# A change to a kernel

A Trainium2 kernel in Tile. Each change is traced through the code before it is run; then its result is given, and at the end why.

## The inputs

The reference program's inputs, by name, type and shape:

~~~text
x: float32 [32, 512, 512]
adj: float32 [32, 512, 512]
L0_gnn_Wq: float32 [512, 512]
L0_gnn_bq: float32 [512]
L0_gnn_Wk: float32 [512, 512]
L0_gnn_bk: float32 [512]
L0_gnn_Wv: float32 [512, 512]
L0_gnn_bv: float32 [512]
L0_gnn_Wo: float32 [512, 512]
L0_gnn_bo: float32 [512]
L0_gnn_gamma: float32 [512]
L0_gnn_beta: float32 [512]
L1_gnn_fc_w: float32 [512, 512]
L1_gnn_fc_b: float32 [512]
L1_gnn_q_w: float32 [1, 512]
L1_gnn_q_b: float32 [1]
L1_gnn_k_w: float32 [1, 512]
L1_gnn_k_b: float32 [1]
~~~

## The kernel

This version passes the check below.

~~~python
from contextlib import ExitStack
import concourse.bass as bass
import concourse.tile as tile
from concourse import mybir
from concourse.bass import ts
from concourse.masks import make_identity
from concourse._compat import with_exitstack
FP = mybir.dt.float32
I32 = mybir.dt.int32
AF = mybir.ActivationFunctionType
ALU = mybir.AluOpType
AX = mybir.AxisListType
PE = mybir.EngineType.PE
P = 128
HEADS = 8
LN_EPS = 1e-5
ADJ_MIN = 1e-8
NEG_INF = -1e9
LEAKY_SLOPE = 0.01
SUM_MIN, SUM_MAX = 1e-17, 1e17
@with_exitstack
def kernel_body(
    ctx: ExitStack,
    tc: tile.TileContext,
    x: bass.AP,
    adj: bass.AP,
    wqT: bass.AP,
    wkT: bass.AP,
    wvT: bass.AP,
    woT: bass.AP,
    fcT: bass.AP,
    bq: bass.AP,
    bk: bass.AP,
    bv: bass.AP,
    bo: bass.AP,
    gamma: bass.AP,
    beta: bass.AP,
    fc_b: bass.AP,
    q_w: bass.AP,
    k_w: bass.AP,
    q_b: bass.AP,
    k_b: bass.AP,
    out: bass.AP,
):
    nc = tc.nc
    B, N, D = x.shape
    DK = D // HEADS
    NC = N // P
    DC = D // P
    NPAIR = HEADS // 2
    SCALE = 1.0 / (DK ** 0.5)
    assert 2 * DK == P and N == 512 and D == 512
    const = ctx.enter_context(tc.tile_pool(name="const", bufs=1))
    nc.scalar.preload_act_table_set("natural_log_exp_and_others")
    ident = const.tile([P, P], FP, name="ident")
    make_identity(nc, ident)
    ones = const.tile([P, P], FP, name="ones")
    nc.gpsimd.memset(ones, 1.0)
    eps = const.tile([P, 1], FP, name="eps")
    nc.gpsimd.memset(eps, LN_EPS)
    seen = const.tile([P, 2 * B + 1], FP, name="seen")
    def load_weight(w, name):
        w_sb = const.tile([P, DC, D], FP, name=name)
        nc.sync.dma_start(out=w_sb, in_=w.rearrange("(c p) o -> p c o", p=P))
        return w_sb
    def load_row(pool, v, name):
        v_sb = pool.tile([P, v.shape[0]], FP, name=name)
        nc.sync.dma_start(out=v_sb, in_=v.partition_broadcast(P))
        return v_sb
    def load_col(pool, v, name):
        v_sb = pool.tile([P, DC], FP, name=name)
        nc.sync.dma_start(out=v_sb, in_=v)
        return v_sb
    def load_b(dst, src):
        nc.sync.dma_start(out=dst, in_=src.rearrange("(c p) d -> p c d", p=P))
    BL = 32
    def load_blocks(dst, src):
        for j in range(P // BL):
            nc.sync.dma_start(
                out=dst[j * BL : (j + 1) * BL, :, :].rearrange("r t (m f) -> r t m f", f=BL),
                in_=src.rearrange("(m r) (t j f) -> j r t m f", r=BL, j=P // BL, f=BL)[j],
            )
    def spread_blocks(dst, src):
        for i in range(P // BL):
            for j in range(P // BL):
                nc.sync.dma_start(
                    out=dst[j * BL : (j + 1) * BL, i, :].rearrange("r (m f) -> r m f", f=BL),
                    in_=src[i * BL : (i + 1) * BL, :, :].rearrange(
                        "r c (t q f) -> q r (c t) f", q=P // BL, f=BL)[j],
                )
    K = {}
    def load_first_constants():
        K["wq"] = load_weight(wqT, "wq")
        K["bq"] = load_col(const, bq, "bq")
        nc.vector.tensor_scalar_mul(K["bq"], K["bq"], SCALE)
        K["wk"] = load_weight(wkT, "wk")
        K["bk"] = load_col(const, bk, "bk")
        K["wv"] = load_weight(wvT, "wv")
    def load_constants():
        K["wo"] = load_weight(woT, "wo")
        K["fc"] = load_weight(fcT, "fc")
        K["bo"] = load_row(const, bo, "bo")
        K["gamma"] = load_row(const, gamma, "gamma")
        K["cc"] = load_row(const, beta, "cc")
        K["q0"] = load_row(const, q_b, "q0")
        K["k0"] = load_row(const, k_b, "k0")
        for name in ("uq", "uk"):
            K[name] = const.tile([P, D], FP, name=name)
    def fold_units(psum, scratch):
        rows, more = scratch
        fcb, qw, kw, junk = (rows[:, i, :] for i in range(4))
        diag = [more[:, 0, :], more[:, 1, :]]
        bvc, gc, bc, part0, part1, col0, col1 = (
            more[:, 2, 4 * i : 4 * i + 4] for i in range(7)
        )
        extra = more[:, 2, 32:34]
        for row, vec in ((fcb, fc_b), (qw, q_w), (kw, k_w)):
            nc.sync.dma_start(out=row, in_=vec.partition_broadcast(P))
        with nc.allow_non_contiguous_dma("three vectors"):
            for col, vec in ((bvc, bv), (gc, gamma), (bc, beta)):
                nc.sync.dma_start(out=col, in_=vec.rearrange("(c p) -> p c", p=P))
        def row_times(col, w, name):
            ps = psum.tile([P, D], FP, tag="m", name=f"ps_{name}")
            for c in range(DC):
                nc.tensor.matmul(
                    ps, col[:, c : c + 1].to_broadcast([P, P]), w[:, c, :],
                    start=(c == 0), stop=(c == DC - 1),
                )
            return ps
        vectors = (
            (qw, col0, part0, diag[0], "uq", K["q0"]),
            (kw, col1, part1, diag[1], "uk", K["k0"]),
        )
        def bias():
            nc.vector.tensor_add(K["bo"], K["bo"], row_times(bvc, K["wo"], "bvwo"))
            for w, col, _, _, _, _ in vectors:
                for c in range(DC):
                    nc.vector.scalar_tensor_tensor(
                        junk, K["fc"][:, c, :], 1.0, w, ALU.mult, ALU.mult,
                        accum_out=col[:, c : c + 1],
                    )
        def offset():
            nc.vector.tensor_add(K["cc"], K["cc"], row_times(bc, K["fc"], "bfc"))
            nc.vector.tensor_add(K["cc"], K["cc"], fcb)
            for w, col, part, dg, _, b0 in vectors:
                nc.vector.tensor_mul(part, col, bc)
                nc.vector.scalar_tensor_tensor(
                    junk, fcb, 1.0, w, ALU.mult, ALU.mult, accum_out=extra[:, 1:2]
                )
                nc.vector.tensor_add(b0, b0, extra[:, 1:2])
                nc.vector.tensor_mul(col, col, gc)
                for c in range(DC):
                    nc.vector.tensor_scalar_mul(dg[:, ts(c, P)], ident, col[:, c : c + 1])
            for c in range(DC):
                nc.vector.tensor_scalar_mul(
                    K["fc"][:, c, :], K["fc"][:, c, :], gc[:, c : c + 1]
                )
        def spread():
            for _, _, part, dg, name, b0 in vectors:
                ps = psum.tile([P, D], FP, tag="m", name=f"ps_{name}")
                nc.tensor.matmul(ps, ones, dg, start=True, stop=True)
                nc.vector.tensor_copy(K[name], ps)
                ps = psum.tile([P, D], FP, tag="m", name=f"ps_{name}_part")
                nc.tensor.matmul(ps[:, :DC], ones, part, start=True, stop=True)
                nc.vector.tensor_reduce(extra[:, 0:1], ps[:, :DC], AX.X, ALU.add)
                nc.vector.tensor_add(b0, b0, extra[:, 0:1])
        return [bias, offset, spread]
    def transpose_units(src, dst, psum, evict, name):
        units = []
        for i in range(4):
            def unit(i=i):
                pt = psum.tile([P, 512], FP, tag="m", name=f"pt_{name}_{i}")
                for c in range(4):
                    nc.tensor.transpose(pt[:, ts(c, P)], src[:, c, ts(i, P)], ident)
                evict(dst[:, i, :], pt)
            units.append(unit)
        return units
    def product(ps, lhs, rhs):
        for i in range(4):
            nc.tensor.matmul(ps, lhs(i), rhs(i), start=(i == 0), stop=(i == 3))
    def v_units(s, psum, name):
        def unit(c):
            pv = psum.tile([P, D], FP, tag="m", name=f"pv_{name}_{c}")
            product(pv, lambda i: s["xT"][:, i, ts(c, P)], lambda i: K["wv"][:, i, :])
            nc.scalar.copy(s["v"][:, c, :], pv)
        return [lambda c=c: unit(c) for c in range(NC)]
    def qk_units(s, p, qT, kT, psum, name):
        def unit(w, b, to, scale, what):
            ps = psum.tile([P, N], FP, tag="m", name=f"p{what}_{name}_{p}")
            product(ps, lambda i: w[:, i, ts(p, P)], lambda i: s["xT"][:, i, :])
            nc.scalar.activation(to, ps, AF.Identity, bias=b[:, p : p + 1], scale=scale)
        return [
            lambda: unit(K["wq"], K["bq"], qT, SCALE, "q"),
            lambda: unit(K["wk"], K["bk"], kT, 1.0, "k"),
        ]
    def wo_units(s, psum, small, name):
        s["mv"] = small.tile([P, NC, 2], FP, tag="mv", name=f"mv_{name}")
        def unit(c):
            n = s["n"][:, c, :]
            pw = psum.tile([P, D], FP, tag="m", name=f"pw_{name}_{c}")
            product(pw, lambda i: s["oT"][i][:, ts(c, P)], lambda i: K["wo"][:, i, :])
            nc.vector.tensor_add(n, pw, n)
            st = small.tile([P, 6], FP, tag="st", name=f"st_{name}_{c}")
            nc.vector.bn_stats(st, n)
            nc.vector.bn_aggr(s["mv"][:, c, :], st)
        return [lambda c=c: unit(c) for c in range(NC)]
    def normalise(s, small, work, name):
        mean, var = s["mv"][:, :, 0], s["mv"][:, :, 1]
        rstd = small.tile([P, NC], FP, tag="rstd", name=f"rstd_{name}")
        t = small.tile([P, NC], FP, tag="rt", name=f"rt_{name}")
        nc.scalar.activation(rstd, var, AF.Ln, bias=eps)
        nc.scalar.activation(rstd, rstd, AF.Exp, scale=-0.5)
        nc.vector.tensor_mul(t, rstd, rstd)
        nc.vector.scalar_tensor_tensor(t, var, LN_EPS, t, ALU.add, ALU.mult)
        nc.vector.tensor_scalar(t, t, -0.5, 1.5, ALU.mult, ALU.add)
        nc.vector.tensor_mul(rstd, rstd, t)
        s["q"] = small.tile([P, NC], FP, tag="q", name=f"q_{name}")
        s["k"] = small.tile([P, NC], FP, tag="k", name=f"k_{name}")
        for c in range(NC):
            n = s["n"][:, c, :]
            nc.vector.tensor_scalar(
                n, n, mean[:, c : c + 1], rstd[:, c : c + 1], ALU.subtract, ALU.mult
            )
            for u, to in ((K["uk"], s["k"]), (K["uq"], s["q"])):
                junk = work.tile([P, D], FP, tag="junk", name=f"junk_{name}_{c}")
                nc.vector.scalar_tensor_tensor(
                    junk, n, 1.0, u, ALU.mult, ALU.mult, accum_out=to[:, c : c + 1]
                )
        nc.vector.tensor_scalar_add(s["k"], s["k"], K["k0"])
        nc.vector.tensor_scalar_add(s["q"], s["q"], K["q0"])
    def spread_k(s, work, dram, name):
        d = dram.tile([NC, P], FP, tag="dk", name=f"dk_{name}")
        with nc.allow_non_contiguous_dma("one column per tile of rows"):
            nc.sync.dma_start(out=d.rearrange("c p -> p c"), in_=s["k"])
        s["kb"] = work.tile([P, NC, P], FP, tag="kb", name=f"kb_{name}")
        nc.sync.dma_start(
            out=s["kb"], in_=d.unsqueeze(0).to_broadcast([P, NC, P])
        )
    def weigh(s, small, name):
        kb = s["kb"].rearrange("p c m -> p (c m)")
        e = s["e"]
        nc.vector.tensor_scalar(e, e, 1.0, -NEG_INF, ALU.subtract, ALU.mult)
        s["r"] = small.tile([P, NC], FP, tag="r", name=f"r_{name}")
        for c in range(NC):
            ec = e[:, c, :]
            nc.vector.scalar_tensor_tensor(ec, kb, s["q"][:, c : c + 1], ec, ALU.add, ALU.add)
            nc.vector.scalar_tensor_tensor(ec, ec, LEAKY_SLOPE, ec, ALU.mult, ALU.max)
            nm = small.tile([P, 1], FP, tag="nm", name=f"nm_{name}_{c}")
            nc.vector.tensor_reduce(nm, ec, AX.X, ALU.max, negate=True)
            nc.scalar.activation(ec, ec, AF.Exp, bias=nm, accum_out=s["r"][:, c : c + 1])
        nc.vector.reciprocal(s["r"], s["r"])
    def residual(s):
        def over(row):
            return row.unsqueeze(1).to_broadcast([P, NC, D])
        nc.vector.tensor_mul(s["yb"], s["n"], over(K["gamma"]))
        nc.vector.tensor_add(s["yb"], s["yb"], over(K["cc"]))
    def z_units(s, psum, name):
        def unit(d):
            pz = psum.tile([P, N], FP, tag="m", name=f"pz_{name}_{d}")
            product(pz, lambda i: s["n"][:, i, ts(d, P)], lambda i: s["eT"][:, i, :])
            nc.scalar.copy(s["zT"][:, d, :], pz)
        return [lambda d=d: unit(d) for d in range(DC)]
    def out_units(s, dst, psum, work, name):
        def unit(c):
            pg = psum.tile([P, D], FP, tag="m", name=f"pg_{name}_{c}")
            product(pg, lambda i: s["zT"][:, i, ts(c, P)], lambda i: K["fc"][:, i, :])
            o = work.tile([P, D], FP, tag="o", name=f"o_{name}_{c}", bufs=2)
            nc.scalar.activation(o, pg, AF.Copy, scale=s["r"][:, c : c + 1])
            nc.vector.tensor_add(o, o, s["yb"][:, c, :])
            nc.sync.dma_start(out=dst[ts(c, P), :], in_=o)
        return [lambda c=c: unit(c) for c in range(NC)]
    def fast(ctx):
        io = ctx.enter_context(tc.tile_pool(name="io", bufs=1))
        act = ctx.enter_context(tc.tile_pool(name="act", bufs=1))
        small = ctx.enter_context(tc.tile_pool(name="small", bufs=4))
        ps_s = ctx.enter_context(tc.tile_pool(name="ps_s", bufs=2, space=bass.MemoryType.PSUM))
        ps_o = ctx.enter_context(tc.tile_pool(name="ps_o", bufs=1, space=bass.MemoryType.PSUM))
        ps_m = ctx.enter_context(tc.tile_pool(name="ps_m", bufs=3, space=bass.MemoryType.PSUM))
        dram = ctx.enter_context(tc.tile_pool(name="dram", bufs=2, space=bass.MemoryType.DRAM))
        S = [dict() for _ in range(B)]
        def load_x(b):
            s = S[b]
            if b == 0:
                s["n"] = act.tile([P, NC, D], FP, tag="n", name=f"n_{b}")
                load_b(s["n"], x[b])
            else:
                s["x"] = io.tile([P, DC, N], FP, tag="x", name=f"x_{b}")
                load_blocks(s["x"], x[b])
        def load_a(b):
            s = S[b]
            s["a"] = io.tile([P, NC, N], FP, tag="a", name=f"a_{b}")
            load_blocks(s["a"], adj[b])
        def load_again(b):
            s = S[b]
            if b == B - 1:
                s["n"] = io.tile([P, NC, D], FP, tag="x", name=f"n_{b}")
            elif b > 0:
                s["n"] = act.tile([P, NC, D], FP, tag="n", name=f"n_{b}")
            if b > 0:
                load_b(s["n"], x[b])
            if b < B - 1:
                s["e"] = act.tile([P, NC, N], FP, tag="L1", name=f"e_{b}", bufs=2)
                load_b(s["e"], adj[b])
            for c in range(NC):
                nc.gpsimd.tensor_add(s["n"][:, c, :], s["n"][:, c, :], K["bo"])
        def load_last_e():
            s = S[B - 1]
            s["e"] = io.tile([P, NC, N], FP, tag="a", name=f"e_{B - 1}")
            load_b(s["e"], adj[B - 1])
        def transposes(dst, src):
            return [
                lambda c=c: nc.vector.transpose(dst[:, c, :], src[:, c, :]) for c in range(4)
            ]
        def xT(b):
            s = S[b]
            s["xT"] = act.tile([P, DC, N], FP, tag="xT", name=f"xT_{b}")
            if b == 0:
                return transpose_units(s["n"], s["xT"], ps_m, nc.scalar.copy, f"x_{b}")
            return transposes(s["xT"], s["x"])
        def cT(b):
            s = S[b]
            s["cT"] = act.tile([P, NC, N], FP, tag="cT", name=f"cT_{b}", bufs=2)
            return transposes(s["cT"], s["a"])
        def v(b):
            s = S[b]
            s["v"] = act.tile([P, NC, D], FP, tag="v", name=f"v_{b}", bufs=2)
            return v_units(s, ps_m, b)
        def qk(b, p):
            s = S[b]
            s["qT", p] = act.tile([P, N], FP, tag="qT", name=f"qT_{b}_{p}", bufs=2)
            s["kT", p] = act.tile([P, N], FP, tag="kT", name=f"kT_{b}_{p}", bufs=2)
            return qk_units(s, p, s["qT", p], s["kT", p], ps_m, b)
        def score(b, p, kc):
            s = S[b]
            sc = ps_s.tile([P, 2, N], FP, tag="s", name=f"sc_{b}_{p}_{kc}")
            for j in range(2):
                rows = slice(j * DK, (j + 1) * DK)
                nc.tensor.matmul(
                    sc[:, j, :], s["kT", p][rows, ts(kc, P)], s["qT", p][rows, :],
                    start=True, stop=True,
                )
            at = act.tile([P, 2, N], FP, tag="at", name=f"at_{b}_{p}_{kc}", bufs=6)
            nc.scalar.activation(at, sc, AF.Exp)
            nc.vector.scalar_tensor_tensor(
                at, s["cT"][:, kc, :].unsqueeze(1).to_broadcast([P, 2, N]), ADJ_MIN, at,
                ALU.max, ALU.mult,
            )
            s["at", p, kc] = at
        def first_sum(b, p):
            s = S[b]
            s["as", p] = act.tile([P, 2, N], FP, tag="as", name=f"as_{b}_{p}", bufs=2)
            nc.vector.tensor_add(s["as", p], s["at", p, 0], s["at", p, 1])
        def last_sums(b, p):
            s = S[b]
            for kc in range(2, NC):
                nc.vector.tensor_add(s["as", p], s["as", p], s["at", p, kc])
        def values(b, p):
            s = S[b]
            s.setdefault("oT", [None] * NPAIR)
            def part(half):
                if half == 0:
                    s["po", p] = ps_o.tile([P, N], FP, tag="po", name=f"po_{b}_{p}")
                for kc in (2 * half, 2 * half + 1):
                    for j in range(2):
                        h = 2 * p + j
                        nc.tensor.matmul(
                            s["po", p][j * DK : (j + 1) * DK, :],
                            s["v"][:, kc, h * DK : (h + 1) * DK],
                            s["at", p, kc][:, j, :],
                            start=(kc == 0), stop=(kc == NC - 1),
                        )
                if half == 1:
                    s["oT"][p] = act.tile([P, N], FP, tag="oT", name=f"oT_{b}_{p}", bufs=6)
                    nc.scalar.copy(s["oT"][p], s["po", p])
            return [lambda: part(0), lambda: part(1)]
        def divide(b, p):
            s = S[b]
            ps = ps_m.tile([P, N], FP, tag="m", name=f"ps_{b}_{p}")
            for h in range(4):
                nc.tensor.matmul(
                    ps[h * BL : (h + 1) * BL, :], ones[:, :BL], s["as", p + h // 2][:, h % 2, :],
                    start=True, stop=True,
                )
            r = act.tile([P, N], FP, tag="r", name=f"r_{b}_{p}", bufs=1)
            nc.scalar.copy(r, ps)
            m = 4 * N // P
            d0 = dram.tile([4, N], FP, tag="d0", name=f"d0_{b}_{p}")
            nc.sync.dma_start(out=d0, in_=r.rearrange("(h r) n -> h r n", r=BL)[:, 0, :])
            c = small.tile([P, 2, m], FP, tag="c", name=f"c_{b}_{p}")
            nc.sync.dma_start(out=c[:, 0, :], in_=d0.rearrange("h (a m) -> (h a) m", m=m))
            i = 2 * b + p // 2
            nc.vector.tensor_scalar(c[:, 1, :], c[:, 0, :], SUM_MAX, None, ALU.is_le)
            nc.vector.scalar_tensor_tensor(
                c[:, 1, :], c[:, 0, :], SUM_MIN, c[:, 1, :], ALU.is_ge, ALU.mult,
                accum_out=seen[:, i : i + 1],
            )
            nc.vector.reciprocal(c[:, 0, :], c[:, 0, :])
            d1 = dram.tile([P, m], FP, tag="d1", name=f"d1_{b}_{p}")
            nc.sync.dma_start(out=d1, in_=c[:, 0, :])
            s["R", p] = act.tile([P, 2, N], FP, tag="R", name=f"R_{b}_{p}")
            d1 = d1.rearrange("(k j a) m -> j k (a m)", k=2, j=2)
            for j in range(2):
                nc.sync.dma_start(
                    out=s["R", p][j * DK : (j + 1) * DK, :, :],
                    in_=d1[j].unsqueeze(0).to_broadcast([DK, 2, N]),
                )
        def scale(b, p):
            s = S[b]
            for k in range(2):
                oT = s["oT"][p + k]
                nc.vector.tensor_mul(oT, oT, s["R", p][:, k, :])
        def divide_here(b, p):
            s = S[b]
            ps = ps_m.tile([P, N], FP, tag="m", name=f"ps_{b}_{p}")
            for j in range(2):
                nc.tensor.matmul(
                    ps[j * DK : (j + 1) * DK, :], ones[:, :DK], s["as", p][:, j, :],
                    start=True, stop=True,
                )
            i = 2 * B - 1 + p % 2
            r = act.tile([P, N], FP, tag="r", name=f"rs_{b}_{p}", bufs=1)
            R = act.tile([P, 2, N], FP, tag="R", name=f"t_{b}_{p}")
            t, junk = R[:, 0, :], R[:, 1, :]
            nc.scalar.activation(r, ps, AF.Ln)
            nc.scalar.activation(r, r, AF.Exp, scale=-1.0)
            nc.vector.tensor_mul(t, ps, r)
            nc.vector.scalar_tensor_tensor(
                junk, ps, SUM_MAX, t, ALU.is_le, ALU.mult, accum_out=seen[:, i : i + 1]
            )
            nc.vector.scalar_tensor_tensor(t, t, 2.0, r, ALU.subtract, ALU.mult)
            oT = s["oT"][p]
            nc.vector.scalar_tensor_tensor(oT, oT, -1.0, t, ALU.mult, ALU.mult)
        def z(b):
            s = S[b]
            s["zT"] = act.tile([P, DC, N], FP, tag="L1", name=f"zT_{b}", bufs=2)
            return z_units(s, ps_m, b)
        def eT(b):
            s = S[b]
            s["eT"] = act.tile([P, NC, N], FP, tag="L1", name=f"eT_{b}", bufs=2)
            if b == B - 1:
                return transpose_units(s["e"], s["eT"], ps_m, nc.scalar.copy, f"e_{b}")
            eP = s["eP"].rearrange("p q (c t f) -> p t c q f", c=NC, f=BL)
            return [lambda t=t: nc.vector.transpose(
                s["eT"][:, t, :].rearrange("p (c q f) -> p c q f", c=NC, f=BL), eP[:, t]
            ) for t in range(NC)]
        def find_range():
            low = const.tile([P, 2], FP, name="low")
            g = seen[:, : 2 * B - 1]
            nc.vector.tensor_scalar(g, g, 4 * N // P - 0.5, None, ALU.is_ge)
            nc.vector.tensor_reduce(low[:, 0:1], g, AX.X, ALU.min)
            t = seen[:, 2 * B - 1 :]
            nc.vector.tensor_scalar_add(t, t, -float(N))
            nc.vector.tensor_mul(t, t, t)
            nc.vector.tensor_scalar(t, t, 0.25, None, ALU.is_le)
            nc.vector.tensor_reduce(low[:, 1:2], t, AX.X, ALU.min)
            pf = ps_m.tile([P, 512], FP, tag="m", name="pf")
            nc.tensor.transpose(pf[:2, :P], low, ident)
            least = const.tile([2, 1], FP, name="least")
            nc.vector.tensor_reduce(least, pf[:2, :P], AX.X, ALU.min)
            one = ps_m.tile([P, 512], FP, tag="m", name="one")
            nc.tensor.transpose(one[:1, :2], least, ident[:2, :2])
            bad = const.tile([1, 1], FP, name="bad")
            nc.vector.tensor_reduce(bad, one[:1, :2], AX.X, ALU.min)
            flag = const.tile([1, 1], I32, name="flag")
            nc.vector.tensor_scalar(flag, bad, -1.0, 1.0, ALU.mult, ALU.add)
            return flag
        def slot(b, p):
            nonlocal rest
            last, nxt = b - 1, b + 1
            def between(long, short):
                n, m, units = len(long), len(short), []
                for i, u in enumerate(long):
                    units.append(u)
                    units += short[i * m // n : (i + 1) * m // n]
                return units
            behind = None
            if p == 0:
                one = []
                if last >= 0:
                    one = values(last, 3) + [lambda: divide(last, 2)]
                    behind = lambda: scale(last, 2)
                two = qk(b, 1)
                three = []
                if b >= 2:
                    two = between(two, eT(b - 2))
                    three = z(b - 2)
            if p == 1:
                one = values(b, 0)
                two = qk(b, 2)
                three = wo_units(S[last], ps_m, small, last) if last >= 0 else [bias]
            if p == 2:
                if last >= 0:
                    normalise(S[last], small, act, last)
                    spread_k(S[last], act, dram, last)
                one = values(b, 1) + [lambda: divide(b, 0)]
                behind = lambda: scale(b, 0)
                two = qk(b, 3)
                three = []
                if b >= 2:
                    three = out_units(S[b - 2], out[b - 2], ps_m, act, b - 2)
                if nxt < B:
                    three = between(three, xT(nxt)) if three else xT(nxt)
                if b == 0:
                    three = [offset] + three
                if b == B - 1 and b >= 2:
                    three, rest = three[:2], three[2:]
            if p == 3:
                one = values(b, 2)
                if b == B - 1:
                    one = one + [lambda: divide_here(b, 2)]
                two = qk(nxt, 0) if nxt < B else []
                if last >= 0:
                    two = two[:1] + [lambda: layer1(last)] + two[1:]
                if b == 0:
                    two = two + [spread]
                if b == B - 1 and b >= 2:
                    two = rest + two
                if nxt < B:
                    two = between(two, cT(nxt))
                three = v(nxt) if nxt < B else []
            for kc in (0, 1):
                score(b, p, kc)
            for u in one:
                u()
            for kc in (2, 3):
                score(b, p, kc)
            for u in two[:1]:
                u()
            first_sum(b, p)
            for u in two[1:]:
                u()
            if behind:
                behind()
            for u in three:
                u()
            last_sums(b, p)
        def layer1(b):
            s = S[b]
            weigh(s, small, b)
            if b < B - 1:
                s["eP"] = io.tile([P, NC, N], FP, tag="a", name=f"eP_{b}")
                spread_blocks(s["eP"], s["e"])
            s["yb"] = act.tile([P, NC, D], FP, tag="yb", name=f"yb_{b}")
            residual(s)
        load_x(0)
        load_first_constants()
        load_a(0)
        load_constants()
        for u in xT(0) + qk(0, 0) + v(0) + cT(0):
            u()
        bias, offset, spread = fold_units(
            ps_m,
            (
                act.tile([P, 4, 512], FP, tag="L1", name="fold_rows", bufs=2),
                act.tile([P, 4, 512], FP, tag="yb", name="fold_more"),
            ),
        )
        rest = []
        for b in range(B):
            for p in range(NPAIR):
                if p == 0 and b + 1 < B:
                    load_x(b + 1)
                if p == 1 and b + 1 < B:
                    load_a(b + 1)
                if p == 1 and b >= 1:
                    load_again(b - 1)
                slot(b, p)
        last = B - 1
        load_again(last)
        for u in values(last, 3) + [lambda: divide_here(last, 3)]:
            u()
        for u in wo_units(S[last], ps_m, small, last):
            u()
        normalise(S[last], small, act, last)
        spread_k(S[last], act, dram, last)
        if last >= 1:
            for u in eT(last - 1) + [load_last_e] + z(last - 1):
                u()
        layer1(last)
        if last >= 1:
            for u in out_units(S[last - 1], out[last - 1], ps_m, act, last - 1):
                u()
        for u in eT(last):
            u()
        flag = find_range()
        for u in z(last) + out_units(S[last], out[last], ps_m, act, last):
            u()
        return flag
    def general(ctx, b):
        act = ctx.enter_context(tc.tile_pool(name="g_act", bufs=1))
        small = ctx.enter_context(tc.tile_pool(name="g_small", bufs=2))
        ps_s = ctx.enter_context(tc.tile_pool(name="g_ps_s", bufs=1, space=bass.MemoryType.PSUM))
        ps_m = ctx.enter_context(tc.tile_pool(name="g_ps_m", bufs=2, space=bass.MemoryType.PSUM))
        dram = ctx.enter_context(tc.tile_pool(name="g_dram", bufs=1, space=bass.MemoryType.DRAM))
        def tile3(name):
            return act.tile([P, 4, 512], FP, name=f"g_{name}")
        def of(t):
            return t[bass.ds(b, 1)].rearrange("o n d -> (o n) d")
        s = {k: tile3(k) for k in ("n", "a", "e", "xT", "v", "yb", "eT", "zT")}
        load_b(s["n"], of(x))
        load_b(s["a"], of(adj))
        load_b(s["e"], of(adj))
        units = transpose_units(s["n"], s["xT"], ps_m, nc.scalar.copy, "gx")
        units += v_units(s, ps_m, "g")
        for u in units:
            u()
        for c in range(NC):
            nc.gpsimd.tensor_add(s["n"][:, c, :], s["n"][:, c, :], K["bo"])
        s["oT"] = []
        for p in range(NPAIR):
            qT = act.tile([P, N], FP, tag="qT", name=f"g_qT_{p}")
            kT = act.tile([P, N], FP, tag="kT", name=f"g_kT_{p}")
            for u in qk_units(s, p, qT, kT, ps_m, "g"):
                u()
            att = act.tile([P, 2, NC, N], FP, tag="att", name=f"g_att_{p}")
            for c in range(NC):
                sc = ps_s.tile([P, 2, N], FP, tag="s", name=f"g_sc_{p}_{c}")
                for j in range(2):
                    rows = slice(j * DK, (j + 1) * DK)
                    nc.tensor.matmul(
                        sc[:, j, :], qT[rows, ts(c, P)], kT[rows, :], start=True, stop=True
                    )
                nmax = small.tile([P, 2], FP, tag="nmax", name=f"g_nmax_{p}_{c}")
                nc.vector.tensor_reduce(nmax, sc, AX.X, ALU.max, negate=True)
                rsum = small.tile([P, 2], FP, tag="rsum", name=f"g_rsum_{p}_{c}")
                for j in range(2):
                    at = att[:, j, c, :]
                    nc.scalar.activation(at, sc[:, j, :], AF.Exp, bias=nmax[:, j : j + 1])
                    nc.vector.scalar_tensor_tensor(
                        at, s["a"][:, c, :], ADJ_MIN, at, ALU.max, ALU.mult,
                        accum_out=rsum[:, j : j + 1],
                    )
                nc.vector.reciprocal(rsum, rsum)
                for j in range(2):
                    at = att[:, j, c, :]
                    nc.vector.tensor_scalar_mul(at, at, rsum[:, j : j + 1])
            po = ps_m.tile([P, N], FP, tag="po", name=f"g_po_{p}", bufs=1)
            for j in range(2):
                for kc in range(NC):
                    pt = ps_m.tile([P, N], FP, tag="m", name=f"g_pa_{p}_{j}_{kc}")
                    for c in range(NC):
                        nc.tensor.transpose(pt[:, ts(c, P)], att[:, j, c, ts(kc, P)], ident)
                    atT = act.tile([P, N], FP, tag="atT", name=f"g_atT_{p}_{j}_{kc}", bufs=2)
                    nc.scalar.copy(atT, pt)
                    h = 2 * p + j
                    nc.tensor.matmul(
                        po[j * DK : (j + 1) * DK, :], s["v"][:, kc, h * DK : (h + 1) * DK], atT,
                        start=(kc == 0), stop=(kc == NC - 1),
                    )
            oT = act.tile([P, N], FP, tag="oT", name=f"g_oT_{p}", bufs=NPAIR)
            nc.vector.tensor_copy(oT, po)
            s["oT"].append(oT)
        for u in wo_units(s, ps_m, small, "g"):
            u()
        normalise(s, small, act, "g")
        spread_k(s, act, dram, "g")
        weigh(s, small, "g")
        residual(s)
        units = transpose_units(s["e"], s["eT"], ps_m, nc.scalar.copy, "ge")
        units += z_units(s, ps_m, "g") + out_units(s, of(out), ps_m, act, "g")
        for u in units:
            u()
    with ExitStack() as inner, tc.manual_schedule(engines={PE}):
        flag = fast(inner)
    again = nc.values_load(flag[0:1, 0:1], min_val=0, max_val=1,
                           skip_runtime_bounds_check_because="it is 0 or 1 by its making")
    with tc.If(again > 0):
        with tc.For_i(0, B, 1) as b, ExitStack() as inner:
            general(inner, b)
def kernel(**inputs):
    import numpy as _np
    import concourse.bacc as _bacc
    import concourse.tile as _tile
    from concourse import mybir as _mybir
    from concourse.bass_utils import run_bass_kernel_spmd as _run
    g = {name: _np.asarray(a) for name, a in inputs.items()}
    d = g["x"].shape[-1]
    laid = {
        "x": g["x"],
        "adj": g["adj"],
        "wqT": g["L0_gnn_Wq"].T,
        "wkT": g["L0_gnn_Wk"].T,
        "wvT": g["L0_gnn_Wv"].T,
        "woT": g["L0_gnn_Wo"].T,
        "fcT": g["L1_gnn_fc_w"].T,
        "bq": g["L0_gnn_bq"].reshape(d // P, P).T,
        "bk": g["L0_gnn_bk"].reshape(d // P, P).T,
        "bv": g["L0_gnn_bv"],
        "bo": g["L0_gnn_bo"],
        "gamma": g["L0_gnn_gamma"],
        "beta": g["L0_gnn_beta"],
        "fc_b": g["L1_gnn_fc_b"],
        "q_w": g["L1_gnn_q_w"].reshape(d),
        "k_w": g["L1_gnn_k_w"].reshape(d),
        "q_b": g["L1_gnn_q_b"],
        "k_b": g["L1_gnn_k_b"],
    }
    nc = _bacc.Bacc("TRN2", target_bir_lowering=False, num_devices=1)
    arrays, args = {}, []
    for name, a in laid.items():
        a = _np.ascontiguousarray(a)
        arrays[f"in_{name}_dram"] = a
        args.append(nc.dram_tensor(f"in_{name}_dram", a.shape, _mybir.dt.from_np(a.dtype), kind="ExternalInput").ap())
    args.append(nc.dram_tensor("out_0_dram", g["x"].shape, FP, kind="ExternalOutput").ap())
    with _tile.TileContext(nc) as tc:
        kernel_body(tc, *args)
    r = _run(nc, [arrays], core_ids=[0])
    return r.results[0]["out_0_dram"]
~~~

## The check

Each version is built for the chip and then run in the instruction-level simulator with its race detector on. The run must end, and the outputs must be finite and agree with the reference within bounds. A version can fail by a data race, a semaphore race, a deadlock, NaN or inf, wrong values, a read of memory that it has not written, or a refusal by the build. The simulator fills memory that was never written with NaN and refuses most reads of bytes that still belong to an earlier tile. Tile gives a tile its slot at its first write; tiles of one tag take their slots in the order in which the code first writes them, while other ready work may be reordered; a deadlock over slots is found when the kernel is built.

## Change 1, to the kernel above

~~~diff
--- before.py
+++ after.py
@@ -11,6 +11,7 @@
 ALU = mybir.AluOpType
 AX = mybir.AxisListType
 PE = mybir.EngineType.PE
+DVE = mybir.EngineType.DVE
 P = 128
 HEADS = 8
 LN_EPS = 1e-5
@@ -49,7 +50,7 @@
     DC = D // P
     NPAIR = HEADS // 2
     SCALE = 1.0 / (DK ** 0.5)
-    assert 2 * DK == P and N == 512 and D == 512
+    assert 2 * DK == P and N == 512 and D == 512 and B >= 2
     const = ctx.enter_context(tc.tile_pool(name="const", bufs=1))
     nc.scalar.preload_act_table_set("natural_log_exp_and_others")
     ident = const.tile([P, P], FP, name="ident")
@@ -214,13 +215,16 @@
         nc.vector.scalar_tensor_tensor(t, var, LN_EPS, t, ALU.add, ALU.mult)
         nc.vector.tensor_scalar(t, t, -0.5, 1.5, ALU.mult, ALU.add)
         nc.vector.tensor_mul(rstd, rstd, t)
-        s["q"] = small.tile([P, NC], FP, tag="q", name=f"q_{name}")
-        s["k"] = small.tile([P, NC], FP, tag="k", name=f"k_{name}")
         for c in range(NC):
             n = s["n"][:, c, :]
             nc.vector.tensor_scalar(
                 n, n, mean[:, c : c + 1], rstd[:, c : c + 1], ALU.subtract, ALU.mult
             )
+    def dots(s, small, work, name):
+        s["q"] = small.tile([P, NC], FP, tag="q", name=f"q_{name}")
+        s["k"] = small.tile([P, NC], FP, tag="k", name=f"k_{name}")
+        for c in range(NC):
+            n = s["n"][:, c, :]
             for u, to in ((K["uk"], s["k"]), (K["uq"], s["q"])):
                 junk = work.tile([P, D], FP, tag="junk", name=f"junk_{name}_{c}")
                 nc.vector.scalar_tensor_tensor(
@@ -236,10 +240,12 @@
         nc.sync.dma_start(
             out=s["kb"], in_=d.unsqueeze(0).to_broadcast([P, NC, P])
         )
+    def mask(s):
+        e = s["e"]
+        nc.vector.tensor_scalar(e, e, 1.0, -NEG_INF, ALU.subtract, ALU.mult)
     def weigh(s, small, name):
         kb = s["kb"].rearrange("p c m -> p (c m)")
         e = s["e"]
-        nc.vector.tensor_scalar(e, e, 1.0, -NEG_INF, ALU.subtract, ALU.mult)
         s["r"] = small.tile([P, NC], FP, tag="r", name=f"r_{name}")
         for c in range(NC):
             ec = e[:, c, :]
@@ -248,6 +254,7 @@
             nm = small.tile([P, 1], FP, tag="nm", name=f"nm_{name}_{c}")
             nc.vector.tensor_reduce(nm, ec, AX.X, ALU.max, negate=True)
             nc.scalar.activation(ec, ec, AF.Exp, bias=nm, accum_out=s["r"][:, c : c + 1])
+    def invert(s):
         nc.vector.reciprocal(s["r"], s["r"])
     def residual(s):
         def over(row):
@@ -341,19 +348,22 @@
                 )
             at = act.tile([P, 2, N], FP, tag="at", name=f"at_{b}_{p}_{kc}", bufs=6)
             nc.scalar.activation(at, sc, AF.Exp)
-            nc.vector.scalar_tensor_tensor(
-                at, s["cT"][:, kc, :].unsqueeze(1).to_broadcast([P, 2, N]), ADJ_MIN, at,
-                ALU.max, ALU.mult,
-            )
             s["at", p, kc] = at
-        def first_sum(b, p):
-            s = S[b]
-            s["as", p] = act.tile([P, 2, N], FP, tag="as", name=f"as_{b}_{p}", bufs=2)
-            nc.vector.tensor_add(s["as", p], s["at", p, 0], s["at", p, 1])
-        def last_sums(b, p):
-            s = S[b]
-            for kc in range(2, NC):
-                nc.vector.tensor_add(s["as", p], s["as", p], s["at", p, kc])
+        def factors(b, p, half):
+            s = S[b]
+            kcs = (2 * half, 2 * half + 1)
+            for kc in kcs:
+                at = s["at", p, kc]
+                nc.vector.scalar_tensor_tensor(
+                    at, s["cT"][:, kc, :].unsqueeze(1).to_broadcast([P, 2, N]), ADJ_MIN, at,
+                    ALU.max, ALU.mult,
+                )
+            if half == 0:
+                s["as", p] = act.tile([P, 2, N], FP, tag="as", name=f"as_{b}_{p}", bufs=2)
+                nc.vector.tensor_add(s["as", p], s["at", p, 0], s["at", p, 1])
+            else:
+                for kc in kcs:
+                    nc.vector.tensor_add(s["as", p], s["as", p], s["at", p, kc])
         def values(b, p):
             s = S[b]
             s.setdefault("oT", [None] * NPAIR)
@@ -388,6 +398,11 @@
             nc.sync.dma_start(out=d0, in_=r.rearrange("(h r) n -> h r n", r=BL)[:, 0, :])
             c = small.tile([P, 2, m], FP, tag="c", name=f"c_{b}_{p}")
             nc.sync.dma_start(out=c[:, 0, :], in_=d0.rearrange("h (a m) -> (h a) m", m=m))
+            s["c", p] = c
+        def divided(b, p):
+            s = S[b]
+            c = s["c", p]
+            m = 4 * N // P
             i = 2 * b + p // 2
             nc.vector.tensor_scalar(c[:, 1, :], c[:, 0, :], SUM_MAX, None, ALU.is_le)
             nc.vector.scalar_tensor_tensor(
@@ -464,77 +479,7 @@
             flag = const.tile([1, 1], I32, name="flag")
             nc.vector.tensor_scalar(flag, bad, -1.0, 1.0, ALU.mult, ALU.add)
             return flag
-        def slot(b, p):
-            nonlocal rest
-            last, nxt = b - 1, b + 1
-            def between(long, short):
-                n, m, units = len(long), len(short), []
-                for i, u in enumerate(long):
-                    units.append(u)
-                    units += short[i * m // n : (i + 1) * m // n]
-                return units
-            behind = None
-            if p == 0:
-                one = []
-                if last >= 0:
-                    one = values(last, 3) + [lambda: divide(last, 2)]
-                    behind = lambda: scale(last, 2)
-                two = qk(b, 1)
-                three = []
-                if b >= 2:
-                    two = between(two, eT(b - 2))
-                    three = z(b - 2)
-            if p == 1:
-                one = values(b, 0)
-                two = qk(b, 2)
-                three = wo_units(S[last], ps_m, small, last) if last >= 0 else [bias]
-            if p == 2:
-                if last >= 0:
-                    normalise(S[last], small, act, last)
-                    spread_k(S[last], act, dram, last)
-                one = values(b, 1) + [lambda: divide(b, 0)]
-                behind = lambda: scale(b, 0)
-                two = qk(b, 3)
-                three = []
-                if b >= 2:
-                    three = out_units(S[b - 2], out[b - 2], ps_m, act, b - 2)
-                if nxt < B:
-                    three = between(three, xT(nxt)) if three else xT(nxt)
-                if b == 0:
-                    three = [offset] + three
-                if b == B - 1 and b >= 2:
-                    three, rest = three[:2], three[2:]
-            if p == 3:
-                one = values(b, 2)
-                if b == B - 1:
-                    one = one + [lambda: divide_here(b, 2)]
-                two = qk(nxt, 0) if nxt < B else []
-                if last >= 0:
-                    two = two[:1] + [lambda: layer1(last)] + two[1:]
-                if b == 0:
-                    two = two + [spread]
-                if b == B - 1 and b >= 2:
-                    two = rest + two
-                if nxt < B:
-                    two = between(two, cT(nxt))
-                three = v(nxt) if nxt < B else []
-            for kc in (0, 1):
-                score(b, p, kc)
-            for u in one:
-                u()
-            for kc in (2, 3):
-                score(b, p, kc)
-            for u in two[:1]:
-                u()
-            first_sum(b, p)
-            for u in two[1:]:
-                u()
-            if behind:
-                behind()
-            for u in three:
-                u()
-            last_sums(b, p)
-        def layer1(b):
+        def softmax(b):
             s = S[b]
             weigh(s, small, b)
             if b < B - 1:
@@ -542,12 +487,79 @@
                 spread_blocks(s["eP"], s["e"])
             s["yb"] = act.tile([P, NC, D], FP, tag="yb", name=f"yb_{b}")
             residual(s)
+            invert(s)
+        def run(units):
+            for u in units:
+                u()
+        def slot(b, p):
+            nonlocal rest
+            last, nxt = b - 1, b + 1
+            for kc in (0, 1):
+                score(b, p, kc)
+            if p == 0 and last >= 0:
+                run(values(last, 3))
+                divide(last, 2)
+            if p > 0:
+                run(values(b, p - 1))
+            if p == 2:
+                divide(b, 0)
+            if p == 3 and b == B - 1:
+                divide_here(b, 2)
+            factors(b, p, 0)
+            if p == 2 and last >= 0:
+                normalise(S[last], small, act, last)
+            if p == 3:
+                scale(b, 0)
+            for kc in (2, 3):
+                score(b, p, kc)
+            factors(b, p, 1)
+            if p < 3:
+                run(qk(b, p + 1))
+            elif nxt < B:
+                run(qk(nxt, 0))
+            if p == 0:
+                if last >= 0:
+                    divided(last, 2)
+                if b >= 2:
+                    run(eT(b - 2))
+                if nxt < B:
+                    load_a(nxt)
+                if b >= 2:
+                    run(z(b - 2))
+                if last >= 0:
+                    scale(last, 2)
+            if p == 1:
+                if nxt < B:
+                    run(cT(nxt))
+                if last >= 0:
+                    mask(S[last])
+                run(wo_units(S[last], ps_m, small, last) if last >= 0 else [bias])
+            if p == 2:
+                divided(b, 0)
+                if last >= 0:
+                    dots(S[last], small, act, last)
+                    spread_k(S[last], act, dram, last)
+                if nxt < B:
+                    run(xT(nxt))
+                units = [offset] if b == 0 else []
+                if b >= 2:
+                    units = out_units(S[b - 2], out[b - 2], ps_m, act, b - 2)
+                if b == B - 1:
+                    units, rest = units[:2], units[2:]
+                run(units)
+            if p == 3:
+                run(rest)
+                if last >= 0:
+                    softmax(last)
+                if b == 0:
+                    spread()
+                if nxt < B:
+                    run(v(nxt))
         load_x(0)
         load_first_constants()
         load_a(0)
         load_constants()
-        for u in xT(0) + qk(0, 0) + v(0) + cT(0):
-            u()
+        run(xT(0) + qk(0, 0) + v(0) + cT(0))
         bias, offset, spread = fold_units(
             ps_m,
             (
@@ -560,31 +572,26 @@
             for p in range(NPAIR):
                 if p == 0 and b + 1 < B:
                     load_x(b + 1)
-                if p == 1 and b + 1 < B:
-                    load_a(b + 1)
                 if p == 1 and b >= 1:
                     load_again(b - 1)
                 slot(b, p)
         last = B - 1
         load_again(last)
-        for u in values(last, 3) + [lambda: divide_here(last, 3)]:
-            u()
-        for u in wo_units(S[last], ps_m, small, last):
-            u()
+        run(values(last, 3))
+        divide_here(last, 3)
+        run(wo_units(S[last], ps_m, small, last))
         normalise(S[last], small, act, last)
+        dots(S[last], small, act, last)
         spread_k(S[last], act, dram, last)
-        if last >= 1:
-            for u in eT(last - 1) + [load_last_e] + z(last - 1):
-                u()
-        layer1(last)
-        if last >= 1:
-            for u in out_units(S[last - 1], out[last - 1], ps_m, act, last - 1):
-                u()
-        for u in eT(last):
-            u()
+        run(eT(last - 1))
+        load_last_e()
+        run(z(last - 1))
+        mask(S[last])
+        softmax(last)
+        run(out_units(S[last - 1], out[last - 1], ps_m, act, last - 1))
+        run(eT(last))
         flag = find_range()
-        for u in z(last) + out_units(S[last], out[last], ps_m, act, last):
-            u()
+        run(z(last) + out_units(S[last], out[last], ps_m, act, last))
         return flag
     def general(ctx, b):
         act = ctx.enter_context(tc.tile_pool(name="g_act", bufs=1))
@@ -653,14 +660,17 @@
         for u in wo_units(s, ps_m, small, "g"):
             u()
         normalise(s, small, act, "g")
+        dots(s, small, act, "g")
         spread_k(s, act, dram, "g")
+        mask(s)
         weigh(s, small, "g")
+        invert(s)
         residual(s)
         units = transpose_units(s["e"], s["eT"], ps_m, nc.scalar.copy, "ge")
         units += z_units(s, ps_m, "g") + out_units(s, of(out), ps_m, act, "g")
         for u in units:
             u()
-    with ExitStack() as inner, tc.manual_schedule(engines={PE}):
+    with ExitStack() as inner, tc.manual_schedule(engines={PE, DVE}):
         flag = fast(inner)
     again = nc.values_load(flag[0:1, 0:1], min_val=0, max_val=1,
                            skip_runtime_bounds_check_because="it is 0 or 1 by its making")
~~~

### Trace

**Step 1, the hunks in order.**
- `DVE` is named, and the assert gains `B >= 2`.
- `normalise` is split. `dots` now makes `q`, `k` and `junk`.
- `mask(s)` leaves `weigh`, and `invert(s)` leaves it too.
- `score` loses its adjacency multiply. `factors(b, p, half)` takes that multiply and the `as` sums (tags `at`, 6 slots; `as`, 2 slots).
- `divide` stops after loading `c`. `divided` does the reciprocal, `d1` and the `R` tile.
- `slot` is rewritten with a new order. `layer1` becomes `softmax`.
- `load_a(nxt)` moves into slot (b,0) and `cT(nxt)` into slot (b,1) (tags `a`, 1; `cT`, 2).
- The tail is rewritten with `run`. `general` calls the split helpers.
- `manual_schedule(engines={PE, DVE})`: Vector work now also keeps the code's order.

**Step 2, names.** Is any removed name still called? `first_sum`, `last_sums` and `layer1` have no caller left. `rest = []` stands before the loop. `s["c", p]` is set in `divide`, which comes before `divided` in both uses: (b,2) for pair 0, and (b+1,0) for pair 2. `K["uk"]` is written by `spread()` in slot (0,3), and its first reader is `dots` in (1,2). Names close.

**Step 3, tag `at`.** Slot (0,0) writes four tiles, and slot (0,1) writes #5 and #6 before `values(0, 0)`. Tiles #7 and #8 come in `score` kc 2,3. They need (0,0,0) and (0,0,1) free, whose readers are `values(0, 0)` and `factors(0,0,0)`, both earlier in the code. `values(b, p-1)` needs `factors(b, p-1, 1)`, also earlier on the Vector queue. Six slots suffice.

**Step 4, tag `as`.** `as(0,2)` is first written in `factors(0,2,0)`. `divide(0, 0)`, which reads `as` 0 and 1, is printed before it, and the same holds for `divide(last, 2)` before `factors(b,0,0)`. In the last batch, `divide_here(b, 2)` reads `as(B-1,2)` earlier than `as(B-1,3)` is written. No cycle over `as`.

**Step 5, tag `a` and `cT`.** `a_0` is read by `cT(0)`, and `a_1` loads in (0,0). `cT(1)` reads it in (0,1). `a_2` loads in (1,0) and is read in (1,1), then `eP_0` is written in (1,3). `eT(0)` in (2,0) reads `eP_0` just before `load_a(3)`. `cT_2` in (1,1) takes the slot of `cT_0`, last read by `factors(0,3,1)`. The order is consistent.

**Step 6, `xT`, `n`, `L1`.** `xT(1)` on Vector in (0,2) follows `qk(0,3)`, the last reader of `xT_0`. `n_1` loads in (2,1), after `z(0)` in (2,0). `L1` runs fold_rows, e_0, eT_0, zT_0, e_1. For `mask(S[1])` in (2,1), `e_1` needs `eT_0` free, which `z(0)` gives earlier. `zT_0` needs `e_0` free, which the `spread_blocks` loads give. These close.

**Step 7, tag `R`.** The pool is `act` with `bufs=1`. `s["R", p] = act.tile([P, 2, N], FP, tag="R", ...)` gives no `bufs` of its own, so there is one slot. `divide_here` uses the same tag: `R = act.tile([P, 2, N], FP, tag="R", name=f"t_{b}_{p}")`. Who frees the slot each time?
- Slot (0,2): `divided(0, 0)` leads to the DMA write of `R_0_0`. The reader is `scale(0, 0)` in (0,3).
- Slot (1,0): `divided(0, 2)` leads to `R_0_2`, and its reader `scale(0, 2)` comes at the end of (1,0). Its slot was freed in (0,3).
- Slot (B-1,0) is the same as (1,0), freed in the same slot.
- Slot (B-1,2): `divided(B-1, 0)` writes `R_{B-1}_0`. It stays live until `scale(B-1, 0)`.
- Slot (B-1,3): the printed order is `run(values(b, p - 1))`, then `divide_here(b, 2)`, then `factors(b, p, 0)`, then `if p == 3: scale(b, 0)`.

So in slot (B-1,3) `divide_here` reaches `nc.vector.tensor_mul(t, ps, r)` with `t = R[:, 0, :]`. This is the first write of `t_{B-1}_2`, and it needs the only `R` slot. The holder `R_{B-1}_0` is released only after both multiplies of `scale(B-1, 0)` have read it: `nc.vector.tensor_mul(oT, oT, s["R", p][:, k, :])`.

**Step 8, can the scheduler step round it?** Before the change, `behind = lambda: scale(b, 0)` ran in slot (b,2), ahead of `divide_here(b, 2)`, and Vector work could also be reordered. Now `engines={PE, DVE}` keeps the code's order on Vector. The `tensor_mul(t, ps, r)` stands ahead of `scale`, and the scale's multiplies stand behind it on the same queue. The first waits for a slot, and the second cannot issue until the first has. No other engine reads `R_{B-1}_0`, so nothing else can release it. The Trainium skill describes the Vector queue as strict FIFO, so later instructions would not pass at run time either.

**Step 9, does B matter?** With B=2 the path is slot (1,3), and with larger B it is slot (B-1,3). `b == B - 1` is always reached under the assert, so the cycle is on every schedule.

**Step 10, the tail and the rest.** `divide_here(last, 3)` takes `R` after `scale`, so it alone would be fine. Tail `eT(last - 1)` follows `run(rest)`, which frees `zT`. `softmax` calls `weigh`, `residual`, then `invert`, and `out_units` reads `r` later. `general` calls `mask` before `weigh` and `invert` before `out_units`. The arithmetic is unchanged, and no new operand touches PSUM through GpSimd. Tile sizes and pool counts are unchanged, so there is no space refusal.

**Step 11, weighing.** The one fault is the single `R` slot: it is wanted by `divide_here(B-1, 2)` while still held for `scale(B-1, 0)`, which is queued behind it on an engine fixed in code order. It is certain on every schedule and would be met while slots are given out at build, before any simulated value. The forecast is a deadlock.

Verdict before the run: it deadlocks (chance of passing: 3 in 100).

### Result

The version deadlocked.

~~~text
DeadlockException: Deadlock detected!
Tile t_31_2_15480 (needed by I-15483, InstTensorTensor from kernel.py::441) is waiting for a slot of tag 'R' of pool 'act' (bufs=1); all of that tag's slots are held by R_31_0_15410.
If the tiles on a line above must be live at the same time, raise bufs= for their tag or give some of them another tag.
  line 715, in kernel: with _tile.TileContext(nc) as tc:
~~~

## Trying a fix

Step 7 found it: `t_31_2` is `divide_here(31, 2)`, the holder `R_31_0` awaits `scale(31, 0)`, and `R` has `bufs=1`. The scale must come first. Tail slip alike: `softmax(last)` writes `yb_31` before `out_units` reads `yb_30`; tag `yb` has one slot, so that pair swaps too.

~~~diff
--- before.py
+++ after.py
@@ -504,6 +504,4 @@
             if p == 2:
                 divide(b, 0)
-            if p == 3 and b == B - 1:
-                divide_here(b, 2)
             factors(b, p, 0)
             if p == 2 and last >= 0:
@@ -511,4 +509,6 @@
             if p == 3:
                 scale(b, 0)
+            if p == 3 and b == B - 1:
+                divide_here(b, 2)
             for kc in (2, 3):
                 score(b, p, kc)
@@ -587,7 +587,7 @@
         load_last_e()
         run(z(last - 1))
+        run(out_units(S[last - 1], out[last - 1], ps_m, act, last - 1))
         mask(S[last])
         softmax(last)
-        run(out_units(S[last - 1], out[last - 1], ps_m, act, last - 1))
         run(eT(last))
         flag = find_range()
~~~

Every reader of `R_31_0` and of `yb_30` now stands ahead of the next writer of its slot, on Vector too. `factors(31, 3, 0)` now precedes `divide_here(31, 2)`, so both `as` slots are held, but `as(31, 1)` was freed by `divide(31, 0)`. `zT_30` and `r_30` exist before the moved `out_units`. No tile grows. The remaining risk is a third tag whose order was misread; a pass is likely. Chance of passing: 90 in 100.

The patched version passed the check.

The run confirms that both cycles are absent in the patched version, which was not run on a chip. It does not prove the `yb` hunk, which no run tested alone. The patch cures the `R` fault but adds more order than needed at the tail: only `residual` had to follow `out_units(S[last - 1], ...)`. With `mask` and `weigh` behind those adds too, their overlap with the preceding products is given up.

## Why change 1 failed

A tile may be first written only after the last use of the old tile whose slot it takes. Where that use and the new tile's first write stand on one engine in manual order, the use has to be printed first. This comes from the stated slot allocation and `manual_schedule(engines={PE, DVE})`.

The earlier passing kernel ran `scale(b, 0)` as `behind` in slot p == 2, ahead of `divide_here`. In its tail the `yb` order was already the wrong way round, but Vector was not manual, so the adds of `out_units` could be moved ahead of `residual`.

On a chip. The build stops while the instructions are being ordered, so no program exists and nothing reaches a chip.

The trace in hindsight. The forecast of a deadlock was right, and steps 7 and 8 decided it. Step 11 is false in "The one fault is the single `R` slot": by the printed lines tag `yb` also has one slot and a cycle of its own in the tail. Step 10 named `residual` inside `softmax` but never asked who still reads the old `yb`. The failing run settles that the build did not reorder Vector work around the `R` wait; it shows nothing on `yb`, since it stopped earlier.

To carry over. When a change puts an engine under manual order, check each tag in printed order, the tail included, and the tags with a single slot first. Where a new tile's first write is on that engine, neither the last use of the tile whose slot it takes nor anything that this use waits for may stand behind the write on that engine.
